# A change to a kernel

A Trainium2 kernel in raw Bass. Each change is traced through the code before it is run; then its result is given, and at the end why.

## The reference

~~~python
import numpy as np
import jax
import jax.numpy as jnp
def _softmax(x, axis=-1):
    return jax.nn.softmax(x, axis=axis)
def _gelu(x):
    return jax.nn.gelu(x, approximate=True)
def _silu(x):
    return jax.nn.silu(x)
def _sigmoid(x):
    return jax.nn.sigmoid(x)
def _layernorm(x, axis=-1, eps=1e-05):
    m = jnp.mean(x, axis=axis, keepdims=True)
    v = jnp.var(x, axis=axis, keepdims=True)
    return (x - m) / jnp.sqrt(v + eps)
def _scatter_add(tgt, idx, src, axis=0):
    return tgt.at[idx].add(src)
def _segment_sum(src, seg, n):
    return jax.ops.segment_sum(src, seg, n)
kernel_name = 'mk_gnn_ffn_d1_gnn_r8_ee8157'
def setup_inputs(seed: int=0):
    np.random.seed(seed)
    _w = jnp.asarray
    def _rec_inputs():
        import jax
        import jax.numpy as jnp
        _gk = jax.random.key(seed)
        x = -0.0002117 + 1 * jax.random.normal(jax.random.fold_in(_gk, 1), (6250, 256), jnp.float32)
        _s = jax.random.randint(jax.random.fold_in(_gk, 2), (100000,), 0, 6250, jnp.int32)
        _d = jax.random.randint(jax.random.fold_in(_gk, 3), (100000,), 0, 6250, jnp.int32)
        _loop = jnp.arange(6250, dtype=jnp.int32)
        src = jnp.concatenate([_s, _d, _loop])
        dst = jnp.concatenate([_d, _s, _loop])
        _o = jnp.argsort(dst, stable=True)
        src = src[_o]
        dst = dst[_o]
        return (x, src, dst)
    x, src, dst = _rec_inputs()
    def _L0_gnn_setup():
        import jax, jax.numpy as jnp
        import numpy as np
        N = 12500
        D = 256
        E = 400000
        key = jax.random.key(seed)
        ks = jax.random.split(key, 8)
        x = jax.random.normal(ks[0], (N, D), dtype=jnp.float32)
        edge_index = jax.random.randint(ks[1], (2, E), 0, N, dtype=jnp.int64)
        s = 1.0 / np.sqrt(D)
        W_l = jax.random.uniform(ks[2], (D, D), dtype=jnp.float32, minval=-s, maxval=s)
        b_l = jax.random.uniform(ks[3], (D,), dtype=jnp.float32, minval=-s, maxval=s)
        W_r = jax.random.uniform(ks[4], (D, D), dtype=jnp.float32, minval=-s, maxval=s)
        ln_gamma = jnp.ones((D,), dtype=jnp.float32)
        ln_beta = jnp.zeros((D,), dtype=jnp.float32)
        return {'x': x, 'edge_index': edge_index, 'W_l': W_l, 'b_l': b_l, 'W_r': W_r, 'ln_gamma': ln_gamma, 'ln_beta': ln_beta}
    _L0_gnn_all = _L0_gnn_setup()
    _L0_gnn_in = {k: v for k, v in _L0_gnn_all.items() if k in ('W_l', 'b_l', 'W_r', 'ln_gamma', 'ln_beta')}
    del _L0_gnn_all
    def _L0_ffn_setup():
        import jax, jax.numpy as jnp
        import numpy as np
        B, S, H, F, E, K = (8, 512, 256, 512, 16, 2)
        EPS = 1e-05
        key = jax.random.key(seed)
        ks = jax.random.split(key, 9)
        sc = 0.02
        return {'x': jax.random.normal(ks[0], (B, S, H), dtype=jnp.float32), 'gate_w': jax.random.normal(ks[1], (H, E), dtype=jnp.float32) * sc, 'gate_b': jnp.zeros((E,), dtype=jnp.float32), 'w1': jax.random.normal(ks[2], (E, H, F), dtype=jnp.float32) * sc, 'b1': jnp.zeros((E, F), dtype=jnp.float32), 'w2': jax.random.normal(ks[3], (E, F, H), dtype=jnp.float32) * sc, 'b2': jnp.zeros((E, H), dtype=jnp.float32), 'gamma': jnp.ones((H,), dtype=jnp.float32), 'beta': jnp.zeros((H,), dtype=jnp.float32)}
    _L0_ffn_all = _L0_ffn_setup()
    _L0_ffn_in = {k: v for k, v in _L0_ffn_all.items() if k in ('gate_w', 'gate_b', 'w1', 'b1', 'w2', 'b2', 'gamma', 'beta')}
    del _L0_ffn_all
    return {'x': x, 'src': src, 'dst': dst, 'L0_gnn_W_l': _L0_gnn_in['W_l'], 'L0_gnn_b_l': _L0_gnn_in['b_l'], 'L0_gnn_W_r': _L0_gnn_in['W_r'], 'L0_gnn_ln_gamma': _L0_gnn_in['ln_gamma'], 'L0_gnn_ln_beta': _L0_gnn_in['ln_beta'], 'L0_ffn_gate_w': _L0_ffn_in['gate_w'], 'L0_ffn_gate_b': _L0_ffn_in['gate_b'], 'L0_ffn_w1': _L0_ffn_in['w1'], 'L0_ffn_b1': _L0_ffn_in['b1'], 'L0_ffn_w2': _L0_ffn_in['w2'], 'L0_ffn_b2': _L0_ffn_in['b2'], 'L0_ffn_gamma': _L0_ffn_in['gamma'], 'L0_ffn_beta': _L0_ffn_in['beta']}
def reference(x, src, dst, L0_gnn_W_l, L0_gnn_b_l, L0_gnn_W_r, L0_gnn_ln_gamma, L0_gnn_ln_beta, L0_ffn_gate_w, L0_ffn_gate_b, L0_ffn_w1, L0_ffn_b1, L0_ffn_w2, L0_ffn_b2, L0_ffn_gamma, L0_ffn_beta):
    import jax
    import jax.numpy as jnp
    def _L0_gnn_ref(x, edge_index, W_l, b_l, W_r, ln_gamma, ln_beta):
        import jax, jax.numpy as jnp
        import numpy as np
        N = 12500
        D = 256
        E = 400000
        src, dst = (edge_index[0], edge_index[1])
        n = x.shape[0]
        msg_sum = jax.ops.segment_sum(x[src], dst, num_segments=n)
        deg = jax.ops.segment_sum(jnp.ones((src.shape[0],), x.dtype), dst, num_segments=n)
        agg = msg_sum / jnp.maximum(deg, 1.0)[:, None]
        f = agg @ W_l.T + b_l + x @ W_r.T
        f = jax.nn.gelu(f, approximate=False)
        mu = jnp.mean(f, axis=-1, keepdims=True)
        var = jnp.var(f, axis=-1, keepdims=True)
        f = (f - mu) * jax.lax.rsqrt(var + 1e-05) * ln_gamma + ln_beta
        return f + x
    def _L0_ffn_ref(x, gate_w, gate_b, w1, b1, w2, b2, gamma, beta):
        import jax, jax.numpy as jnp
        import numpy as np
        B, S, H, F, E, K = (8, 512, 256, 512, 16, 2)
        EPS = 1e-05
        gate_logits = x @ gate_w + gate_b
        topk_vals, topk_idx = jax.lax.top_k(gate_logits, K)
        topk_w = jax.nn.softmax(topk_vals, axis=-1)
        h = jax.nn.relu(jnp.einsum('bsh,ehf->bsef', x, w1) + b1)
        expert_out = jnp.einsum('bsef,efh->bseh', h, w2) + b2
        sel = jnp.take_along_axis(expert_out, topk_idx[:, :, :, None], axis=2)
        moe = jnp.sum(topk_w[..., None] * sel, axis=2)
        y = x + moe
        mu = jnp.mean(y, axis=-1, keepdims=True)
        var = jnp.var(y, axis=-1, keepdims=True)
        return (y - mu) / jnp.sqrt(var + EPS) * gamma + beta
    edge_index = jnp.stack([src, dst])
    x = x + _L0_gnn_ref(_layernorm(x, axis=-1), edge_index, L0_gnn_W_l, L0_gnn_b_l, L0_gnn_W_r, L0_gnn_ln_gamma, L0_gnn_ln_beta)
    x = x + _L0_ffn_ref(_layernorm(x, axis=-1)[None], L0_ffn_gate_w, L0_ffn_gate_b, L0_ffn_w1, L0_ffn_b1, L0_ffn_w2, L0_ffn_b2, L0_ffn_gamma, L0_ffn_beta)[0]
    return x
_drawn_inputs = setup_inputs
def setup_inputs(seed=0):
    import zlib
    import numpy as np
    out = dict(_drawn_inputs(seed))
    spreads = {'L0_gnn_ln_gamma': (1.0, 0.2),
     'L0_gnn_ln_beta': (0.0, 0.1),
     'L0_ffn_gate_b': (0.0, 0.375),
     'L0_ffn_b1': (0.0, 0.8),
     'L0_ffn_b2': (0.0, 0.352),
     'L0_ffn_gamma': (1.0, 0.2),
     'L0_ffn_beta': (0.0, 0.1)}
    factors = {'L0_ffn_w1': 2.961}
    for name, (base, spread) in spreads.items():
        noise = np.random.default_rng([zlib.crc32(name.encode()), seed]).standard_normal(out[name].shape)
        drawn = base * np.exp(spread * noise) if base else spread * noise
        out[name] = jnp.asarray(drawn.astype(out[name].dtype))
    for name, factor in factors.items():
        out[name] = (out[name] * factor).astype(out[name].dtype)
    return out
~~~

## The kernel

This version passes the check below. Parts that the changes do not touch are left out, as marked.

~~~python
from contextlib import ExitStack
import concourse.bass as bass
from concourse import mybir
F32 = mybir.dt.float32
I32 = mybir.dt.int32
ALU = mybir.AluOpType
ACT = mybir.ActivationFunctionType
AX = mybir.AxisListType
P = 128
EPS = 1e-5
class Tile:
    def __init__(self, i, c, unroll):
        self.i, self.c, self.unroll = i, c, unroll
        self.slot = c % 2
        self.n = unroll * i + c if isinstance(i, int) else i * unroll + c
    def __add__(self, k):
        return Tile(self.i, self.c + k, self.unroll)
    def inside(self, total):
        return not isinstance(self.i, int) or 0 <= self.n < total
    def slot_of(self, slots):
        return self.c % slots
    def uses(self, slots):
        assert self.unroll % slots == 0
        return self.i * (self.unroll // slots) + self.c // slots + 1
def pipelined(eng, total, before, after, step, unroll=2):
    first = -(-after // unroll) * unroll
    rounds = (total - before - first) // unroll
    for n in range(-before, first):
        step(Tile(0, n, unroll))
    with eng.Fori(0, rounds) as i:
        for c in range(unroll):
            step(Tile(i, first + c, unroll))
    for n in range(first + unroll * rounds, total + after):
        step(Tile(0, n, unroll))
def build(nc, x, src_t, dst_t, edges, heads, w_l, w_r, b_l, gamma1, beta1, gate_w, gate_b, w1, b1, w2, b2,
          gamma2, beta2, out):
    NODES, D = out.shape
    T = x.shape[0] // P
    CHUNKS = edges.shape[0]
    E, _, F = w1.shape
    KD, KF = D // P, F // P
    CPT = src_t.shape[1] // T
    MARGIN = 6
    RING, OHS = 11, 15
    PER_TILE = CPT + 2 * MARGIN
# ... lines 46 to 49 left out
    NI = -(-(CHUNKS + T - 1) // P) * P
    IC = NI // P
    B = 7
    NB = T // B
    assert T == B * NB and T % 2 == 1
    JPB = 3
    G0 = T // 2 + 1
    GROUPS = ((0, G0), (G0, T))
    JOBS = [-(-(2 * (b - a) * P + E * (P - 1)) // P) for a, b in GROUPS]
    JOB0 = (0, JOBS[0])
    MT = sum(JOBS)
    WITH_JOBS = T - JOBS[0] // JPB
    assert JOBS[0] == JPB * (T - WITH_JOBS) and WITH_JOBS % 2 == 1 and WITH_JOBS > G0 and JOBS[0] % 6 == 0
    LS, US = 3, 6
    LOOPED = G0 // US
    assert all(j > 6 + 12 * LOOPED for j in JOBS)
    DA = D + 1
    RS = D + 4
    xn_d = nc.dram_tensor("xn_d", [T * P, D], F32).ap()
    x1_d = nc.dram_tensor("x1_d", [T * P, D], F32).ap()
    xs_d = [nc.dram_tensor(f"xs{g}_d", [JOBS[g] * P, D], F32).ap() for g in range(2)]
    ys_d = [nc.dram_tensor(f"ys{g}_d", [JOBS[g] * P, D], F32).ap() for g in range(2)]
    tt_d = nc.dram_tensor("tt_d", [IC, P], I32).ap()
    with ExitStack() as ctx:
        def sb(name, cols, dt=F32):
            return ctx.enter_context(nc.sbuf_tensor(name, [P, cols], dt))
        def sem(name):
            return ctx.enter_context(nc.semaphore(name))
        bank = [ctx.enter_context(nc.psum_tensor(f"bank{i}", [P, 512], F32)) for i in range(8)]
        XN = T * D
        WORK = 30810
        big = sb("big", XN + WORK)
        xn2_all = big[:, 0:XN]
        cursor = [0]
        def part(base, cols):
            at = base + cursor[0]
            cursor[0] += cols
            assert base + cursor[0] <= (XN + WORK if base else XN)
            return big[:, at:at + cols]
# ... lines 89 to 92 left out
        src_all = part(XN, T * CPT).bitcast(I32)
        rel_all = part(XN, T * CPT)
        w2_base = cursor[0]
        dst_i = part(XN, T * CPT).bitcast(I32)
        first_node = part(XN, T * CPT)
        inside_ = part(XN, T * CPT)
        cursor[0] = w2_base
        w2_sb = part(XN, E * KF * D)
        job_base = cursor[0]
        w1_s = [part(XN, KD * F) for _ in range(LS)]
        b2_s = [part(XN, D) for _ in range(LS)]
        xs_s = [part(XN, D) for _ in range(LS)]
        xs_t = part(XN, D)
        h_t = [part(XN, F) for _ in range(2)]
        y_s = [part(XN, D) for _ in range(2)]
        TE = G0 * E
        cursor[0] = job_base
# ... lines 110 to 147 left out
        ident = sb("ident", P)
        below = sb("below", P)
        ones = sb("ones", P)
        zeros = sb("zeros", D)
        g2_sb = sb("g2_sb", D)
        be2_sb = sb("be2_sb", D)
        stats = sb("stats", T * 6)
        st = {n: sb(f"st_{n}", T) for n in ("sum", "dif", "var", "std", "mean", "rstd", "nmr")}
        item_no = sb("item_no", IC)
        item_c = sb("item_c", IC)
        item_ci = sb("item_ci", IC, I32)
        item_t = sb("item_t", IC)
        item_nt = sb("item_nt", IC)
        item_tc = sb("item_tc", IC)
# ... lines 162 to 167 left out
        pos_i = sb("pos_i", 2 * T, I32)
# ... lines 169 to 186 left out
        xs0_out = sem("xs0_out")
# ... lines 188 to 193 left out
        x1b_ready, x1b_out, w2_in, d_x1_in = [sem(n) for n in ("x1b_ready", "x1b_out", "w2_in", "d_x1_in")]
# ... lines 195 to 198 left out
        job_in = [sem(f"job_in{k}") for k in range(LS)]
        y_out = [sem(f"y_out{k}") for k in range(2)]
        xt_done, xst_ready, h_done, ht_ready, y_done, y_ready = [sem(n) for n in (
            "xt_done", "xst_ready", "h_done", "ht_ready", "y_done", "y_ready")]
        dy_in = [sem(f"dy_in{k}") for k in range(US)]
        dy_used, dvar_ready, dstd_ready, do_ready, d_out = [sem(n) for n in ("dy_used", "dvar_ready", "dstd_ready", "do_ready", "d_out")]
        EVEN = (B + 1) // 2
        block = ctx.enter_context(nc.Block())
        def is_even(eng):
            return eng.If(eng.value_load(flag_i[0:1, 0:1], min_val=0, max_val=P) >= P)
        def turn(eng, s, value):
            if isinstance(value, int):
                if value > 0:
                    eng.wait_ge(s, value)
            else:
                eng.wait_ge(s, value)
                eng.sem_inc(turns, 1)
        def stage_end(eng, k):
            eng.drain().then_inc(stage[k], 1)
            eng.wait_ge(stage[k], 5)
        def cols(t, n, width):
            return t[:, bass.ds(n * width, width)] if not isinstance(n, int) else t[:, n * width:(n + 1) * width]
        def rows3(t, n):
            r = t[bass.ds(n * (B * P), B * P), :] if not isinstance(n, int) else t[n * B * P:(n + 1) * B * P, :]
            return r.rearrange("(t p) d -> p t d", p=P)
        def by_tile(a):
            return a.rearrange("p (t d) -> p t d", d=D)
        def dram_rows(t, n, count=P):
            return t[bass.ds(n * P, count), :] if not isinstance(n, int) else t[n * P:n * P + count, :]
        def expert_of(eng, job):
            return eng.value_load(et_i[0:1, bass.ds(job.n, 1)] if not isinstance(job.n, int) else et_i[0:1, job.n:job.n + 1],
                                  min_val=0, max_val=E - 1)
        def dense_jobs(g, eng, step, others=None):
            start, end = JOB0[g], JOB0[g] + JOBS[g]
            for c in range(start, start + 6):
                step(Tile(0, c, 12), c == start, False)
            with eng.Fori(0, LOOPED) as i:
                for c in range(12):
                    step(Tile(i, start + 6 + c, 12), False, False)
                    if others:
                        others(i, c)
            for c in range(start + 6 + 12 * LOOPED, end):
                step(Tile(0, c, 12), False, c == end - 1)
        @block.sync
        def _(sp):
# ... lines 244 to 247 left out
            for dst, src in ((g2_sb, gamma2), (be2_sb, beta2), (g1_sb, gamma1), (be1_sb, beta1)):
                sp.dma_start(dst[:, :], src.to_broadcast([P, D])).then_inc(params_in, 16)
            sp.dma_start(bl_sb[0:1, :], b_l).then_inc(params_in, 16)
            sp.dma_start(gb_sb[0:1, :], gate_b).then_inc(params_in, 16)
# ... lines 252 to 256 left out
                sp.dma_start(rows3(xn_d, c), by_tile(cols(xn, c, B * D))).then_inc(xn_out, 16)
            sp.wait_ge(xn_out, 16 * NB)
            sp.wait_ge(tables_in, 16)
            sp.wait_ge(params_in, 16 * 9)
            stage_end(sp, 0)
            sp.dma_start(b1_sb[:, :], b1).then_inc(w2_in, 16)
            def w2_load():
                for e in range(E):
                    sp.dma_start(w2_sb.rearrange("p (e k h) -> p e k h", e=E, k=KF)[:, e],
                                 w2.rearrange("e (k p) h -> p e k h", p=P)[:, e]).then_inc(w2_in, 16)
            for g in range(2):
                sp.dma_start(xs_d[g].rearrange("(p m) d -> p m d", p=P),
                             zeros[:, :].rearrange("p (a d) -> p a d", a=1).to_broadcast([P, JOBS[g], D])).then_inc(xs0_out, 16)
            def node_load(n):
                turn(sp, nt_done, n)
                turn(sp, s_ready, n)
                sp.dma_start(nxn[:, :], dram_rows(xn_d, n)).then_inc(node_in, 16)
                sp.dma_start(nx[:, :], dram_rows(x, n)).then_inc(node_in, 16)
            def job_load(g, job):
                k = job.slot_of(LS)
                e = expert_of(sp, job)
                sp.dma_start(xs_s[k], dram_rows(xs_d[g], (job + -JOB0[g]).n)).then_inc(job_in[k], 16)
                sp.dma_start(b2_s[k], b2[bass.ds(e, 1), :].to_broadcast([P, D])).then_inc(job_in[k], 16)
                sp.dma_start(w1_s[k].rearrange("p (a k f) -> p a k f", a=1, k=KD),
                             w1[bass.ds(e, 1)].rearrange("e (k p) f -> p e k f", p=P)).then_inc(job_in[k], 16)
            def job_step(g, job, load=True):
                turn(sp, y_ready, job.n + 2)
                if load:
                    job_load(g, job + LS)
                sp.dma_start(dram_rows(ys_d[g], (job + -JOB0[g]).n), y_s[job.slot]).then_inc(y_out[job.slot], 16)
            def x1_store(n):
                turn(sp, x1b_ready, n + 1)
                sp.dma_start(dram_rows(x1_d, n), x1b_s[:, :]).then_inc(x1b_out, 16)
            def jobs_start(g):
                sp.wait_ge(routed, g + 1)
                a, b = GROUPS[g]
                sp.wait_ge(sc_out, 32 * b)
                for c in range(LS):
                    job_load(g, Tile(0, JOB0[g] + c, 12))
            with is_even(sp):
                sp.dma_start(nxn[:, :], dram_rows(xn_d, 0)).then_inc(node_in, 16)
                sp.dma_start(nx[:, :], dram_rows(x, 0)).then_inc(node_in, 16)
                w2_load()
                x1_store(0)
                with sp.Fori(1, WITH_JOBS - 1) as n:
                    node_load(n)
                    x1_store(n)
                node_load(WITH_JOBS - 1)
                jobs_start(0)
                def tile_step(t, jobs, loads):
                    job_step(0, jobs[0], loads[0])
                    node_load(t.n)
                    job_step(0, jobs[1], loads[0])
                    job_step(0, jobs[2], loads[1])
                    x1_store(t.n - 1)
                with sp.Fori(0, (T - WITH_JOBS) // 2 - 1) as i:
                    for c in range(2):
                        tile_step(Tile(i, WITH_JOBS + c, 2), [Tile(i, JPB * c + k, 2 * JPB) for k in range(JPB)], (True, True))
                for c in range(2):
                    tile_step(Tile(0, T - 2 + c, 2), [Tile(0, JOBS[0] - (2 - c) * JPB + k, 2 * JPB) for k in range(JPB)], (c == 0, c == 0))
                x1_store(T - 1)
            with sp.Else():
                sp.dma_start(head_i, heads.to_broadcast([P, CHUNKS])).then_inc(heads_in, 16)
                sp.wait_ge(ti_ready, 1)
                sp.dma_start(tt_d, item_ti[0:IC, :]).then_inc(ti_out, 16)
                sp.wait_ge(ti_out, 16)
# ... lines 323 to 325 left out
                stage_end(sp, 2)
                sp.dma_start(nxn[:, :], dram_rows(xn_d, 0)).then_inc(node_in, 16)
                sp.dma_start(nx[:, :], dram_rows(x, 0)).then_inc(node_in, 16)
                x1_store(0)
                with sp.Fori(1, T) as n:
                    node_load(n)
                    x1_store(n)
                stage_end(sp, 3)
                w2_load()
                jobs_start(0)
                dense_jobs(0, sp, lambda job, first, last: job_step(0, job, (job + LS).inside(JOBS[0])))
            for k in range(2):
                sp.wait_ge(y_out[k], 16 * (JOBS[0] // 2 + 1))
            sp.wait_ge(x1b_out, 16 * (T + 1))
            stage_end(sp, 4)
            jobs_start(1)
            def x1_load(block):
                sp.dma_start(by_tile(d_x1), x1_d[bass.ds(block * (US * P), US * P), :].rearrange("(t p) d -> p t d", p=P)).then_inc(d_x1_in, 16)
            x1_load(0)
            def result_out(block, c):
                if c == 11:
                    turn(sp, do_ready, block + 1)
                    x1_load(block + 1)
                    sp.dma_start(out[bass.ds(block * (US * P), US * P), :].rearrange("(t p) d -> p t d", p=P), by_tile(d_o)).then_inc(d_out, 16)
            dense_jobs(1, sp, lambda job, first, last: job_step(1, job, (job + LS).inside(MT)), result_out)
            for k in range(2):
                sp.wait_ge(y_out[k], 16 * ((MT + 1 - k) // 2 + 1))
            stage_end(sp, 5)
            with sp.Fori(LOOPED, T // US - 1) as block:
                turn(sp, do_ready, block + 1)
                x1_load(block + 1)
                sp.dma_start(out[bass.ds(block * (US * P), US * P), :].rearrange("(t p) d -> p t d", p=P), by_tile(d_o)).then_inc(d_out, 16)
            last = T // US
            sp.wait_ge(do_ready, last)
            sp.dma_start(d_x1[:, 0:D], x1_d[(T - 1) * P:T * P, :]).then_inc(d_x1_in, 16)
            sp.dma_start(out[(last - 1) * US * P:last * US * P, :].rearrange("(t p) d -> p t d", p=P), by_tile(d_o)).then_inc(d_out, 16)
            sp.wait_ge(do_ready, T // US + 1)
            sp.dma_start(out[(T - 1) * P:NODES, :], d_o[0:NODES - (T - 1) * P, 0:D]).then_inc(d_out, 16)
# ... lines 364 to 366 left out
        def _(pool):
            def count_up(t, pattern, base=0, channel_multiplier=0):
                return pool.iota(t, pattern=pattern, base=base, channel_multiplier=channel_multiplier, allow_small_or_imprecise_dtypes=True)
# ... lines 370 to 372 left out
            count_up(e_no[:, :], [[1, E]]).then_inc(consts_ready, 1)
            count_up(m_no[:, :], [[1, max(JOBS)]]).then_inc(consts_ready, 1)
            pool.memset(ident[:, :], 0.0).then_inc(consts_ready, 1)
            pool.memset(below[:, :], 1.0).then_inc(consts_ready, 1)
            pool.memset(ones[:, :], 1.0).then_inc(consts_ready, 1)
            pool.memset(zeros[:, :], 0.0).then_inc(consts_ready, 1)
            pool.wait_ge(consts_ready, 9)
            pool.affine_select(out=ident[:, :], in_=ident[:, :], compare_op=ALU.not_equal, fill=1.0, base=0,
# ... lines 381 to 384 left out
            def gather_tile(t):
                turn(pool, now_ready, 2 * t.n + 2)
                for j in range(CPT):
                    turn(pool, mme_done, t.n * PER_TILE + (ends[j - RING] if j >= RING else ends[j - RING + CPT] - PER_TILE))
                    k = j % RING
                    at = t.slot * CPT + j
                    pool.indirect_dma_start(rows[:, k * RS:k * RS + D], None, xn_d,
                                            bass.IndirectOffsetOnAxis(ap=src_now[:, at:at + 1], axis=0)).then_inc(rowse_in[k], 16)
            def scatter(g):
                pool.wait_ge(routed, g + 1)
                pool.wait_ge(xs0_out, 32)
                for n in range(*GROUPS[g]):
                    for c in range(2):
                        at = 2 * n + c
                        pool.indirect_dma_start(xs_d[g], bass.IndirectOffsetOnAxis(ap=pos_i[:, at:at + 1], axis=0),
                                                xn2_all[:, n * D:(n + 1) * D], None).then_inc(sc_out, 16)
            with is_even(pool):
                gather_tile(Tile(0, 0, 2))
                with pool.Fori(0, (WITH_JOBS - 1) // 2) as i:
                    gather_tile(Tile(i, 1, 2))
                    gather_tile(Tile(i, 2, 2))
# ... lines 406 to 409 left out
            with pool.Else():
# ... lines 411 to 413 left out
                for j in range(IC):
                    pool.indirect_dma_start(pairs_i[:, j * 2 * P:(j + 1) * 2 * P], None, edges,
                                            bass.IndirectOffsetOnAxis(ap=item_ci[:, j:j + 1], axis=0)).then_inc(pairs_in, 16)
                pool.wait_ge(pairs_in, 16 * IC)
                stage_end(pool, 1)
                with pool.Fori(0, NI // 16) as g:
                    for q in range(4):
                        turn(pool, idx_ready, 4 * g + q + 1)
                        for k in range(4 * q, 4 * q + 4):
                            pool.indirect_dma_start(rows_g[:, k * RS:k * RS + D], None, xn_d,
                                                    bass.IndirectOffsetOnAxis(ap=src_stage[:, k:k + 1], axis=0)).then_inc(rows_in[k], 16)
                stage_end(pool, 2)
                stage_end(pool, 3)
# ... lines 427 to 429 left out
            for n in range(T):
# ... lines 431 to 435 left out
                for c, slot in enumerate((d_y1, d_y2)):
                    at = 2 * n + c
                    pool.indirect_dma_start(slot[:, k * D:(k + 1) * D], None, ys_d[n >= G0],
                                            bass.IndirectOffsetOnAxis(ap=pos_i[:, at:at + 1], axis=0)).then_inc(dy_in[k], 16)
            stage_end(pool, 6)
        @block.scalar
        def _(act):
            act.wait_ge(var_ready, 1)
            act.activation(st["std"][:, :], st["var"][:, :], ACT.Sqrt).then_inc(std_ready, 1)
            act.wait_ge(norm_ready, 1)
            with act.Fori(0, NB) as i:
                for k in range(EVEN, B):
                    n = B * i + k
                    act.activation(cols(xn, n, D), cols(xn, n, D), ACT.Identity,
                                   scale=cols(st["rstd"], n, 1), bias=cols(st["nmr"], n, 1)).then_inc(xn_odd, 1)
            stage_end(act, 0)
            def node_act(piece, n):
# ... lines 453 to 467 left out
            def job_act(piece, job):
                if piece == "x":
                    turn(act, xt_done, job.n + 1)
                    act.activation(xs_t, bank[5][:, 0:D], ACT.Copy).then_inc(xst_ready, 1)
                elif piece == "relu":
                    e = expert_of(act, job)
                    turn(act, h_done, job.n + 1)
                    for f in range(KF):
                        ins = act.activation(h_t[job.slot][:, f * P:(f + 1) * P], bank[6][:, f * P:(f + 1) * P], ACT.Relu,
                                             bias=b1_sb[:, bass.ds(e * KF + f, 1)])
                    ins.then_inc(ht_ready, 1)
            def route_act(g):
                a, b = GROUPS[g]
                act.wait_ge(diff_ready, g + 1)
                act.activation(ed[:, a:b], v2[:, a:b], ACT.Exp).then_inc(exp_ready, 1)
            NODE_PIECES = ("t", "gelu", "std1", "std2", "keep")
            WITH_JOB_PIECES = (("x", 0), ("relu", 0), ("x", 1), "t", ("relu", 1), "gelu", "std1", ("x", 2), "std2", ("relu", 2), "keep")
            def stage_tile(t):
                turn(act, mme_done, (t.n - 1) * PER_TILE)
                act.activation(src_now[:, t.slot * CPT:(t.slot + 1) * CPT], cols(src_all, t.n, CPT), ACT.Copy).then_inc(now_ready, 1)
                act.activation(rel_now[:, t.slot * CPT:(t.slot + 1) * CPT], cols(rel_all, t.n, CPT), ACT.Copy).then_inc(now_ready, 1)
# ... lines 489 to 500 left out
                def tile_step(t, jobs, stage_next):
                    if stage_next:
                        stage_tile(t + 1)
                    for piece in WITH_JOB_PIECES:
                        if isinstance(piece, str):
                            node_act(piece, t.n - 1)
                        else:
                            job_act(piece[0], jobs[piece[1]])
# ... lines 509 to 546 left out
            def d_std_of(block, c):
                if c == 7:
                    turn(act, dvar_ready, block + 1)
                    act.activation(d_std[:, :], d_var[:, :], ACT.Sqrt).then_inc(dstd_ready, 1)
# ... lines 551 to 556 left out
        def _(pe):
# ... lines 558 to 615 left out
            def dense_pe(job, first, last):
                if first:
                    job_pe("xt", job)
                job_pe("h", job)
                if not last:
                    job_pe("xt", job + 1)
                if not first:
                    job_pe("y", job + -1)
                if last:
                    job_pe("y", job)
            def route_pe(g):
                a, b = GROUPS[g]
                pe.wait_ge(both_ready, g + 1)
                for m, mask in enumerate((below, ones)):
                    pe.matmul(bank[5 + m][:, 0:(b - a) * E], mask[:, :], both[:, 0:(b - a) * E], start=True, stop=True).then_inc(counts_done, 1)
            JOB_AT = {0: ("xt", 0), 2: ("h", 0), 5: ("y", 0), 9: ("xt", 1), 12: ("h", 1), 16: ("y", 1), 19: ("xt", 2), 22: ("h", 2), 26: ("y", 2)}
            PE_AT = {10: "transpose", 13: "linear", 24: "transpose2", 28: "gate"}
# ... lines 633 to 647 left out
            with is_even(pe):
# ... lines 649 to 653 left out
                pe.wait_ge(routed, 1)
                pe.wait_ge(w2_in, 16 * (E + 1))
                with pe.Fori(0, (T - WITH_JOBS) // 2) as i:
                    for c in range(2):
                        sum_tile(Tile(i, WITH_JOBS + c, 2), jobs=[Tile(i, JPB * c + k, 2 * JPB) for k in range(JPB)])
                for b in range(2):
                    pe.matmul(bank[b][:, 0:DA], zeros[:, 0:P], iota3[:, 0:DA], start=False, stop=True).then_inc(mme_done, 1)
                for piece in PE_AT.values():
                    node_pe(piece, T - 1)
            with pe.Else():
# ... lines 664 to 672 left out
                with pe.Fori(0, NI // 16) as g:
                    for k in range(16):
# ... lines 675 to 678 left out
                        pe.matmul(bank[k % 8][:, 0:DA], onehot_g[:, k * P:(k + 1) * P], rows_g[:, k * RS:k * RS + DA],
                                  start=True, stop=True).then_inc(mm_done, 1)
                stage_end(pe, 2)
                with pe.Fori(0, T) as n:
# ... lines 683 to 686 left out
                pe.wait_ge(routed, 1)
                pe.wait_ge(w2_in, 16 * (E + 1))
                dense_jobs(0, pe, dense_pe)
            stage_end(pe, 4)
# ... lines 691 to 696 left out
        def _(dve):
            def then(_):
                dve.drain()
            def var_of(stat, mv, var):
                then(dve.bn_aggr(mv, stat))
                return dve.tensor_scalar(var, mv[:, 1:2], EPS, None, ALU.add)
# ... lines 703 to 712 left out
            then(dve.tensor_tensor(inside_, inside_, first_node, ALU.mult))
            dve.tensor_reduce(out=flag_f[:, :], in_=inside_, axis=AX.X, op=ALU.min).then_inc(ok_ready, 1)
            for c in range(NB):
                dve.wait_ge(x_in[c], 16)
                with dve.Fori(0, B) as i:
                    dve.bn_stats(stats[:, bass.ds((i + c * B) * 6, 6)], xn[:, bass.ds((i + c * B) * D, D)])
            s = stats[:, :].rearrange("p (t s) -> p s t", s=6)
            dve.drain()
            dve.tensor_tensor(st["sum"][:, :], s[:, 1], s[:, 4], ALU.add)
            dve.tensor_tensor(st["dif"][:, :], s[:, 1], s[:, 4], ALU.subtract)
            then(dve.tensor_tensor(st["var"][:, :], s[:, 2], s[:, 5], ALU.add))
            then(dve.tensor_tensor(st["dif"][:, :], st["dif"][:, :], st["dif"][:, :], ALU.mult))
            then(dve.scalar_tensor_tensor(out=st["var"][:, :], in0=st["dif"][:, :], scalar=D / 4, in1=st["var"][:, :],
                                          op0=ALU.mult, op1=ALU.add))
            dve.tensor_scalar(st["var"][:, :], st["var"][:, :], 1.0 / D, EPS, ALU.mult, ALU.add).then_inc(var_ready, 1)
            dve.tensor_scalar(st["mean"][:, :], st["sum"][:, :], 0.5, None, ALU.mult)
            dve.wait_ge(std_ready, 1)
            then(dve.reciprocal(st["rstd"][:, :], st["std"][:, :]))
            then(dve.scalar_tensor_tensor(out=st["nmr"][:, :], in0=st["mean"][:, :], scalar=-1.0, in1=st["rstd"][:, :],
                                          op0=ALU.mult, op1=ALU.mult).then_inc(norm_ready, 1))
# ... lines 733 to 735 left out
                    dve.tensor_scalar(cols(xn, n, D), cols(xn, n, D), cols(st["mean"], n, 1), cols(st["rstd"], n, 1),
                                      ALU.subtract, ALU.mult).then_inc(xn_even, 1)
# ... lines 738 to 746 left out
            def node_dve(piece, n, total=None):
                if piece == "s":
                    turn(dve, node_in, 32 * n + 32)
                    then(dve.tensor_tensor(s_s[:, :], nx[:, :], nxn[:, :], ALU.add).then_inc(s_ready, 1))
                    dve.tensor_tensor(s_s[:, :], s_s[:, :], be1_sb[:, :], ALU.add)
                elif piece == "mean":
# ... lines 753 to 767 left out
                elif piece == "xn2":
# ... lines 769 to 772 left out
                    turn(dve, x1b_out, 16 * n + 16)
                    dve.tensor_tensor(x1b_s[:, :], x1_s[:, :], be2_sb[:, :], ALU.add).then_inc(x1b_ready, 1)
                elif piece == "xn2t":
                    turn(dve, xn2t_done, n + 1)
# ... lines 777 to 779 left out
                    dve.tensor_copy(cols(logits, n, E), bank[3][:, D:D + E]).then_inc(lg_ready, 1)
            DVE_AT = {5: "s", 8: "mean", 17: "stats1", 20: "x1", 23: "xn2", 26: "xn2t", 31: "logits"}
            order = list(DVE_AT.values())
            def job_dve(job):
                turn(dve, y_done, job.n + 1)
                turn(dve, y_out[job.slot], 16 * job.uses(2))
                dve.tensor_tensor(y_s[job.slot], bank[7][:, 0:D], b2_s[job.slot_of(LS)], ALU.add).then_inc(y_ready, 1)
            def route_dve(g):
                a, b = GROUPS[g]
                N = (b - a) * E
                def te(x):
                    return x[:, 0:N].rearrange("p (t e) -> p t e", e=E)
                def over_e(x):
                    return x.rearrange("p (t a) -> p t a", a=1).to_broadcast([P, b - a, E])
                def over_t(x):
                    return x.rearrange("p (a e) -> p a e", a=1).to_broadcast([P, b - a, E])
                for lg, v, i, oh in ((logits[:, a * E:b * E], v1, i1, oh1), (lg2, v2, i2, oh2)):
                    v, i = v[:, a:b], i[:, a:b]
                    then(dve.tensor_reduce(out=v, in_=te(lg), axis=AX.X, op=ALU.max))
                    then(dve.tensor_tensor(te(eq), te(lg), over_e(v), ALU.is_equal))
                    then(dve.scalar_tensor_tensor(out=te(cand), in0=te(eq), scalar=-float(E), in1=over_t(e_no[:, :]), op0=ALU.mult, op1=ALU.add))
                    then(dve.tensor_reduce(out=i, in_=te(cand), axis=AX.X, op=ALU.min))
                    then(dve.tensor_tensor(te(oh), te(cand), over_e(i), ALU.is_equal))
                    if oh is oh1:
                        then(dve.scalar_tensor_tensor(out=lg2[:, 0:N], in0=oh[:, 0:N], scalar=-3.0e38, in1=lg, op0=ALU.mult, op1=ALU.add))
                dve.tensor_tensor(both[:, 0:N], oh1[:, 0:N], oh2[:, 0:N], ALU.add).then_inc(both_ready, 1)
                dve.tensor_tensor(v2[:, a:b], v2[:, a:b], v1[:, a:b], ALU.subtract).then_inc(diff_ready, 1)
                dve.wait_ge(exp_ready, g + 1)
                then(dve.tensor_scalar(p1[:, a:b], ed[:, a:b], 1.0, None, ALU.add))
                then(dve.reciprocal(p1[:, a:b], p1[:, a:b]))
                dve.tensor_tensor(p2[:, a:b], ed[:, a:b], p1[:, a:b], ALU.mult)
                dve.wait_ge(counts_done, 2 * g + 2)
                for m, dst in enumerate((cum, tot)):
                    dve.tensor_copy(dst[:, 0:N], bank[5 + m][:, 0:N])
                dve.drain()
                for e in range(E):
                    dve.tensor_tensor_scan(te(inc)[:, :, e], ones[:, 0:b - a], te(tot)[:, :, e], 0.0, ALU.mult, ALU.add)
                dve.drain()
                then(dve.tensor_scalar(nt_i[:, :], inc[:, N - E:N], float(P - 1), None, ALU.add))
                then(dve.tensor_scalar(nt_i[:, :], nt_i[:, :], 7, None, ALU.arith_shift_right))
                then(dve.tensor_copy(nt_f[:, :], nt_i[:, :]))
                then(dve.tensor_tensor_scan(end_f[:, :], ones[:, 0:E], nt_f[:, :], 0.0, ALU.mult, ALU.add))
                then(dve.tensor_tensor(base_f[:, :], end_f[:, :], nt_f[:, :], ALU.subtract))
                then(dve.tensor_scalar(base_f[:, :], base_f[:, :], float(P), None, ALU.mult))
                then(dve.tensor_tensor(pos_all[:, 0:N], inc[:, 0:N], tot[:, 0:N], ALU.subtract))
                then(dve.tensor_tensor(pos_all[:, 0:N], pos_all[:, 0:N], cum[:, 0:N], ALU.add))
                then(dve.tensor_tensor(te(pos_all), te(pos_all), over_t(base_f[:, :]), ALU.add))
                for c, oh in enumerate((oh1, oh2)):
                    then(dve.tensor_tensor(prod[:, 0:N], oh[:, 0:N], pos_all[:, 0:N], ALU.mult))
                    then(dve.tensor_reduce(out=posf[:, 2 * a:2 * b].rearrange("p (t c) -> p t c", c=2)[:, :, c], in_=te(prod), axis=AX.X, op=ALU.add))
                dve.tensor_copy(pos_i[:, 2 * a:2 * b], posf[:, 2 * a:2 * b])
                M = JOBS[g]
                c3 = cmp_[0:1, 0:M * E].rearrange("p (m e) -> p m e", e=E)
                then(dve.tensor_tensor(c3, end_f[0:1, :].rearrange("p (a e) -> p a e", a=1).to_broadcast([1, M, E]),
                                       m_no[0:1, 0:M].rearrange("p (m a) -> p m a", a=1).to_broadcast([1, M, E]), ALU.is_le))
                then(dve.tensor_reduce(out=et_f[0:1, 0:M], in_=c3, axis=AX.X, op=ALU.add))
                then(dve.tensor_scalar(et_i[0:1, JOB0[g]:JOB0[g] + M], et_f[0:1, 0:M], float(E - 1), None, ALU.min))
                dve.sem_inc(routed, 1)
            JOB_AT = {10: 0, 19: 1, 29: 2}
            def onehots_of(t, first=False, jobs=None):
                turn(dve, now_ready, 2 * t.n + 2)
                for j in range(CPT):
# ... lines 842 to 848 left out
                    for m, side in enumerate(parts[j]):
                        at = (ends[j] - len(parts[j]) + m) % OHS
                        dve.tensor_scalar(onehot[:, at * P:(at + 1) * P], iota3[:, (side + 1) * P:(side + 2) * P],
                                          rel_now[:, t.slot * CPT + j:t.slot * CPT + j + 1], None, ALU.is_equal).then_inc(ohe_ready, 1)
            with is_even(dve):
                then(dve.memset(rows.rearrange("p (k r) -> p k r", r=RS)[:, :, D:D + 1], 1.0))
# ... lines 855 to 883 left out
                def make_onehots(q, item0):
                    for k in range(4):
                        dst = item_dst[:, bass.ds(item0 + k, 1)] if not isinstance(item0, int) else item_dst[:, item0 + k:item0 + k + 1]
                        s = 4 * q + k
                        dve.tensor_scalar(onehot_g[:, s * P:(s + 1) * P], iota3[:, P:2 * P], dst, None, ALU.is_equal).then_inc(oh_ready, 1)
                def accumulate(q, item0):
                    _, tiles = nc.values_load_multi_w_load_instructions(
                        tile_of_item[0:1, bass.ds(item0, 4)], engines=(mybir.EngineType.DVE,), min_val=0, max_val=T - 1)
                    turn(dve, mm_done, item0 + 20)
                    for k in range(4):
                        a = acc[:, bass.ds(tiles[k] * DA, DA)]
                        dve.tensor_tensor(a, a, bank[4 * (q % 2) + k][:, 0:DA], ALU.add).then_inc(acc_done, 1)
                        dve.drain()
# ... lines 897 to 911 left out
            def combine(block, k):
                n = block * US + k
                o = d_o[:, k * D:(k + 1) * D]
                turn(dve, dy_in[k], (block + 1) * 32)
                if k == 0:
                    turn(dve, d_out, (block + 1) * 16)
                then(dve.scalar_tensor_tensor(out=o, in0=d_y1[:, k * D:(k + 1) * D], scalar=cols(p1, n, 1), in1=cols(xn2_all, n, D), op0=ALU.mult, op1=ALU.add))
                then(dve.scalar_tensor_tensor(out=o, in0=d_y2[:, k * D:(k + 1) * D], scalar=cols(p2, n, 1), in1=o, op0=ALU.mult, op1=ALU.add).then_inc(dy_used, 1))
                dve.bn_stats(d_stat[:, 6 * k:6 * k + 6], o)
            def variances(tiles):
                dve.drain()
                for k in range(tiles):
                    dve.bn_aggr(d_mv[:, 2 * k:2 * k + 2], d_stat[:, 6 * k:6 * k + 6])
                dve.drain()
                dve.tensor_scalar(d_var[:, 0:tiles], d_mv[:, 0:2 * tiles].rearrange("p (b c) -> p b c", c=2)[:, :, 1], EPS, None, ALU.add).then_inc(dvar_ready, 1)
            def deviations(block):
                turn(dve, dstd_ready, block + 1)
                then(dve.reciprocal(d_rstd[:, :], d_std[:, :]))
            def results(block, ks, last):
                for k in ks:
                    o = d_o[:, k * D:(k + 1) * D]
                    dve.scalar_tensor_tensor(out=o, in0=o, scalar=d_mv[:, 2 * k:2 * k + 1], in1=g2_sb[:, :], op0=ALU.subtract, op1=ALU.mult)
                dve.drain()
                turn(dve, d_x1_in, (block + 1) * 16)
                for k in ks:
                    o = d_o[:, k * D:(k + 1) * D]
                    ins = dve.scalar_tensor_tensor(out=o, in0=o, scalar=d_rstd[:, k:k + 1], in1=d_x1[:, k * D:(k + 1) * D], op0=ALU.mult, op1=ALU.add)
                if last:
                    ins.then_inc(do_ready, 1)
            def beside_jobs(block, c):
                if c < US:
                    combine(block, c)
                elif c == US:
                    variances(US)
                elif c == 8:
                    deviations(block)
                    results(block, (0, 1), False)
                elif c == 9:
                    results(block, (2, 3), False)
                elif c == 10:
                    results(block, (4, 5), True)
# ... lines 953 to 966 left out
def kernel(**inputs):
# ... lines 968 to 976 left out
    experts, _, f = a["L0_ffn_w1"].shape
# ... lines 978 to 998 left out
    args = [nc.dram_tensor(name, v.shape, mybir.dt.from_np(v.dtype), kind="ExternalInput").ap() for name, v in arrays.items()]
    out = nc.dram_tensor("out", (nodes, d), F32, kind="ExternalOutput").ap()
# ... lines 1001 to 1004 left out
~~~

## The check

Each version is built for the chip and then run in the instruction-level simulator with its race detector on. The run must end, and the outputs must be finite and agree with the reference within bounds. A version can fail by a data race, a semaphore race, a deadlock, NaN or inf, wrong values, a read of memory that it has not written, or a refusal by the build. The simulator fills memory that was never written with NaN and refuses most reads of bytes that still belong to an earlier tile.

## Change 1, to the kernel above

~~~diff
--- before.py
+++ after.py
@@ -67,7 +67,7 @@
     RS = D + 4
     xn_d = nc.dram_tensor("xn_d", [T * P, D], F32).ap()
     x1_d = nc.dram_tensor("x1_d", [T * P, D], F32).ap()
-    xs_d = [nc.dram_tensor(f"xs{g}_d", [JOBS[g] * P, D], F32).ap() for g in range(2)]
+    xs_d = nc.dram_tensor("xs_d", [MT * P, D], F32).ap()
     ys_d = [nc.dram_tensor(f"ys{g}_d", [JOBS[g] * P, D], F32).ap() for g in range(2)]
     tt_d = nc.dram_tensor("tt_d", [IC, P], I32).ap()
     with ExitStack() as ctx:
@@ -77,7 +77,7 @@
             return ctx.enter_context(nc.semaphore(name))
         bank = [ctx.enter_context(nc.psum_tensor(f"bank{i}", [P, 512], F32)) for i in range(8)]
         XN = T * D
-        WORK = 30810
+        WORK = 30810 + 3 * D
         big = sb("big", XN + WORK)
         xn2_all = big[:, 0:XN]
         cursor = [0]
@@ -96,11 +96,13 @@
         dst_i = part(XN, T * CPT).bitcast(I32)
         first_node = part(XN, T * CPT)
         inside_ = part(XN, T * CPT)
+        stats = part(XN, T * 6)
+        st = {n: part(XN, T) for n in ("sum", "dif", "var", "std", "mean", "rstd", "nmr")}
         cursor[0] = w2_base
         w2_sb = part(XN, E * KF * D)
         job_base = cursor[0]
         w1_s = [part(XN, KD * F) for _ in range(LS)]
-        b2_s = [part(XN, D) for _ in range(LS)]
+        b2_s = [part(XN, D) for _ in range(2 * LS)]
         xs_s = [part(XN, D) for _ in range(LS)]
         xs_t = part(XN, D)
         h_t = [part(XN, F) for _ in range(2)]
@@ -151,8 +153,6 @@
         zeros = sb("zeros", D)
         g2_sb = sb("g2_sb", D)
         be2_sb = sb("be2_sb", D)
-        stats = sb("stats", T * 6)
-        st = {n: sb(f"st_{n}", T) for n in ("sum", "dif", "var", "std", "mean", "rstd", "nmr")}
         item_no = sb("item_no", IC)
         item_c = sb("item_c", IC)
         item_ci = sb("item_ci", IC, I32)
@@ -260,13 +260,16 @@
             sp.wait_ge(params_in, 16 * 9)
             stage_end(sp, 0)
             sp.dma_start(b1_sb[:, :], b1).then_inc(w2_in, 16)
-            def w2_load():
-                for e in range(E):
-                    sp.dma_start(w2_sb.rearrange("p (e k h) -> p e k h", e=E, k=KF)[:, e],
-                                 w2.rearrange("e (k p) h -> p e k h", p=P)[:, e]).then_inc(w2_in, 16)
-            for g in range(2):
-                sp.dma_start(xs_d[g].rearrange("(p m) d -> p m d", p=P),
-                             zeros[:, :].rearrange("p (a d) -> p a d", a=1).to_broadcast([P, JOBS[g], D])).then_inc(xs0_out, 16)
+            def w2_load(e):
+                sp.dma_start(w2_sb.rearrange("p (e k h) -> p e k h", e=E, k=KF)[:, bass.ds(e, 1)],
+                             w2[bass.ds(e, 1)].rearrange("e (k p) h -> p e k h", p=P)).then_inc(w2_in, 16)
+            ZEROS = MT // (WITH_JOBS - 1)
+            assert MT % (WITH_JOBS - 1) == 0
+            def xs_zero(n):
+                rows_n = ZEROS * P
+                to = xs_d[bass.ds(n * rows_n, rows_n), :] if not isinstance(n, int) else xs_d[n * rows_n:(n + 1) * rows_n, :]
+                sp.dma_start(to.rearrange("(p m) d -> p m d", p=P),
+                             zeros[:, :].rearrange("p (a d) -> p a d", a=1).to_broadcast([P, ZEROS, D])).then_inc(xs0_out, 16)
             def node_load(n):
                 turn(sp, nt_done, n)
                 turn(sp, s_ready, n)
@@ -275,15 +278,20 @@
             def job_load(g, job):
                 k = job.slot_of(LS)
                 e = expert_of(sp, job)
-                sp.dma_start(xs_s[k], dram_rows(xs_d[g], (job + -JOB0[g]).n)).then_inc(job_in[k], 16)
-                sp.dma_start(b2_s[k], b2[bass.ds(e, 1), :].to_broadcast([P, D])).then_inc(job_in[k], 16)
+                sp.dma_start(xs_s[k], dram_rows(xs_d, job.n)).then_inc(job_in[k], 16)
+                sp.dma_start(b2_s[job.slot_of(2 * LS)], b2[bass.ds(e, 1), :].to_broadcast([P, D])).then_inc(job_in[k], 16)
                 sp.dma_start(w1_s[k].rearrange("p (a k f) -> p a k f", a=1, k=KD),
                              w1[bass.ds(e, 1)].rearrange("e (k p) f -> p e k f", p=P)).then_inc(job_in[k], 16)
-            def job_step(g, job, load=True):
+            def next_load(g, job):
+                if (job + LS).inside(JOB0[g] + JOBS[g]):
+                    turn(sp, h_done, job.n + 1)
+                    job_load(g, job + LS)
+            def result_store(g, job):
                 turn(sp, y_ready, job.n + 2)
-                if load:
-                    job_load(g, job + LS)
                 sp.dma_start(dram_rows(ys_d[g], (job + -JOB0[g]).n), y_s[job.slot]).then_inc(y_out[job.slot], 16)
+            def dense_step(g, job):
+                next_load(g, job + 1)
+                result_store(g, job)
             def x1_store(n):
                 turn(sp, x1b_ready, n + 1)
                 sp.dma_start(dram_rows(x1_d, n), x1b_s[:, :]).then_inc(x1b_out, 16)
@@ -293,27 +301,37 @@
                 sp.wait_ge(sc_out, 32 * b)
                 for c in range(LS):
                     job_load(g, Tile(0, JOB0[g] + c, 12))
+                next_load(g, Tile(0, JOB0[g], 12))
             with is_even(sp):
                 sp.dma_start(nxn[:, :], dram_rows(xn_d, 0)).then_inc(node_in, 16)
                 sp.dma_start(nx[:, :], dram_rows(x, 0)).then_inc(node_in, 16)
-                w2_load()
                 x1_store(0)
-                with sp.Fori(1, WITH_JOBS - 1) as n:
+                with sp.Fori(1, 1 + E) as n:
                     node_load(n)
+                    xs_zero(n - 1)
+                    w2_load(n - 1)
                     x1_store(n)
+                with sp.Fori(1 + E, WITH_JOBS - 1) as n:
+                    node_load(n)
+                    xs_zero(n - 1)
+                    x1_store(n)
+                xs_zero(WITH_JOBS - 2)
                 node_load(WITH_JOBS - 1)
                 jobs_start(0)
-                def tile_step(t, jobs, loads):
-                    job_step(0, jobs[0], loads[0])
+                def job_step(job):
+                    result_store(0, job)
+                    next_load(0, job + 1)
+                def tile_step(t, jobs):
+                    job_step(jobs[0])
                     node_load(t.n)
-                    job_step(0, jobs[1], loads[0])
-                    job_step(0, jobs[2], loads[1])
+                    job_step(jobs[1])
+                    job_step(jobs[2])
                     x1_store(t.n - 1)
                 with sp.Fori(0, (T - WITH_JOBS) // 2 - 1) as i:
                     for c in range(2):
-                        tile_step(Tile(i, WITH_JOBS + c, 2), [Tile(i, JPB * c + k, 2 * JPB) for k in range(JPB)], (True, True))
+                        tile_step(Tile(i, WITH_JOBS + c, 2), [Tile(i, JPB * c + k, 2 * JPB) for k in range(JPB)])
                 for c in range(2):
-                    tile_step(Tile(0, T - 2 + c, 2), [Tile(0, JOBS[0] - (2 - c) * JPB + k, 2 * JPB) for k in range(JPB)], (c == 0, c == 0))
+                    tile_step(Tile(0, T - 2 + c, 2), [Tile(0, JOBS[0] - (2 - c) * JPB + k, 2 * JPB) for k in range(JPB)])
                 x1_store(T - 1)
             with sp.Else():
                 sp.dma_start(head_i, heads.to_broadcast([P, CHUNKS])).then_inc(heads_in, 16)
@@ -331,9 +349,13 @@
                     node_load(n)
                     x1_store(n)
                 stage_end(sp, 3)
-                w2_load()
+                with sp.Fori(0, E) as e:
+                    w2_load(e)
+                    xs_zero(e)
+                with sp.Fori(E, WITH_JOBS - 1) as n:
+                    xs_zero(n)
                 jobs_start(0)
-                dense_jobs(0, sp, lambda job, first, last: job_step(0, job, (job + LS).inside(JOBS[0])))
+                dense_jobs(0, sp, lambda job, first, last: dense_step(0, job))
             for k in range(2):
                 sp.wait_ge(y_out[k], 16 * (JOBS[0] // 2 + 1))
             sp.wait_ge(x1b_out, 16 * (T + 1))
@@ -347,7 +369,7 @@
                     turn(sp, do_ready, block + 1)
                     x1_load(block + 1)
                     sp.dma_start(out[bass.ds(block * (US * P), US * P), :].rearrange("(t p) d -> p t d", p=P), by_tile(d_o)).then_inc(d_out, 16)
-            dense_jobs(1, sp, lambda job, first, last: job_step(1, job, (job + LS).inside(MT)), result_out)
+            dense_jobs(1, sp, lambda job, first, last: dense_step(1, job), result_out)
             for k in range(2):
                 sp.wait_ge(y_out[k], 16 * ((MT + 1 - k) // 2 + 1))
             stage_end(sp, 5)
@@ -392,11 +414,11 @@
                                             bass.IndirectOffsetOnAxis(ap=src_now[:, at:at + 1], axis=0)).then_inc(rowse_in[k], 16)
             def scatter(g):
                 pool.wait_ge(routed, g + 1)
-                pool.wait_ge(xs0_out, 32)
+                pool.wait_ge(xs0_out, 16 * (WITH_JOBS - 1))
                 for n in range(*GROUPS[g]):
                     for c in range(2):
                         at = 2 * n + c
-                        pool.indirect_dma_start(xs_d[g], bass.IndirectOffsetOnAxis(ap=pos_i[:, at:at + 1], axis=0),
+                        pool.indirect_dma_start(xs_d, bass.IndirectOffsetOnAxis(ap=pos_i[:, at:at + 1], axis=0),
                                                 xn2_all[:, n * D:(n + 1) * D], None).then_inc(sc_out, 16)
             with is_even(pool):
                 gather_tile(Tile(0, 0, 2))
@@ -716,7 +738,7 @@
                 dve.wait_ge(x_in[c], 16)
                 with dve.Fori(0, B) as i:
                     dve.bn_stats(stats[:, bass.ds((i + c * B) * 6, 6)], xn[:, bass.ds((i + c * B) * D, D)])
-            s = stats[:, :].rearrange("p (t s) -> p s t", s=6)
+            s = stats.rearrange("p (t s) -> p s t", s=6)
             dve.drain()
             dve.tensor_tensor(st["sum"][:, :], s[:, 1], s[:, 4], ALU.add)
             dve.tensor_tensor(st["dif"][:, :], s[:, 1], s[:, 4], ALU.subtract)
@@ -783,7 +805,7 @@
             def job_dve(job):
                 turn(dve, y_done, job.n + 1)
                 turn(dve, y_out[job.slot], 16 * job.uses(2))
-                dve.tensor_tensor(y_s[job.slot], bank[7][:, 0:D], b2_s[job.slot_of(LS)], ALU.add).then_inc(y_ready, 1)
+                dve.tensor_tensor(y_s[job.slot], bank[7][:, 0:D], b2_s[job.slot_of(2 * LS)], ALU.add).then_inc(y_ready, 1)
             def route_dve(g):
                 a, b = GROUPS[g]
                 N = (b - a) * E
~~~

### Trace

1. The diff, hunk by hunk.
- `xs_d` becomes one DRAM tensor of `[MT * P, D]`. `ys_d` stays a list of two.
- `WORK` grows by `3 * D` columns.
- `stats` and `st` move into `big`, and the separate allocations go.
- `b2_s` goes from 3 to 6 slots.
- `w2_load` takes an expert index. `xs_zero(n)` replaces the two large zero DMAs on `xs0_out`.
- `job_load` reads `xs_d` at `job.n`. `job_step` is split into `next_load` (waits `h_done`) and `result_store` (waits `y_ready`).
- `jobs_start` also issues one `next_load`. The sync branches are rearranged.
- `scatter` waits `16 * (WITH_JOBS - 1)` and writes `xs_d`.
- The DVE reads `stats` as an AP and `b2_s` by `slot_of(2 * LS)`.

2. Constants. 6250 nodes give T=49, with B=7, NB=7 and G0=25. D=256, F=512, E=16, KD=2, KF=4.
JOBS[0] = ceil((6400+2032)/128) = 66 and JOBS[1] = ceil((6144+2032)/128) = 64, so MT=130.
WITH_JOBS = 49-22 = 27. ZEROS = 130/26 = 5, and the assert holds.

3. Does `big` still hold everything? The job area grows by three `b2_s` slots, 768 columns, which is exactly the growth of `WORK`. The moved tables take 294+343 = 637 columns after `inside_`, over a `w2_sb` of 16384 columns. The net SBUF growth is 131 columns, or 524 bytes a partition. The total cannot be formed from the printed lines.

4. Can `w2_load` overwrite `stats` or `st` while they are in use? ACT and DVE read them when normalising `xn`. The sync engine issues `w2_load` only after `stage_end(sp, 0)`, which waits for all five engines, each of which drains first. ACT's last printed use of `st["rstd"]` precedes `stage_end(act, 0)`. The end of the DVE's stage is left out. The bytes are written by `bn_stats` and the following operations before they are read, under the same names. Nothing printed contradicts the overlay.

5. Is all of `xs_d` zeroed, and does the count fit? In the even branch the first loop gives n-1 = 0..15, the second 16..24, and then comes `xs_zero(25)`. That is 26 DMAs of 640 rows, or 16640 = 130*128 rows. `xs0_out` reaches 416, which is the awaited value. Since it is the full total, the DMA page's warning about intermediate values of a shared semaphore does not bite. The odd branch zeroes 0..15 and 16..25, also 26. `w2_load` runs 16 times plus `b1`, so `w2_in` reaches 16*17, as the PE expects.

6. Shapes of `w2_load`: the destination is [128,1,4,256] and the source is `p e k h` with the same counts. Partitions are in dim 0. Legal in the same manner as the `w1` load.

7. Is a slot refilled too early? `next_load(g, job + 1)` waits for `h_done` >= job+2 and loads job+4.
- For job 0 it loads job 4 into slot 1, last used by job 1. Its `xs_s` and `w1_s` are read by "xt" and "h" of job 1; the skill says TensorE matmuls complete in program order, and "h" follows "xt".
- `b2_s` of job 4 uses slot 4, which is free. For job 2, job 6 goes to slot 0, whose reader is the add of job 0. `result_store(1)` has already waited for `y_ready` >= 3, which the add of job 1 gives if one initial increment exists, as the passing `job.n + 2` requires.
- In the even branch the store of job 2 comes first, so the order is stronger. The unrolls 6 and 12 are multiples of 6 and every engine numbers the jobs alike, so slots agree between engines.

8. Does the new wait deadlock? At the start, `next_load` of job 0 needs "h" of job 0, whose loads are issued.
In the even tile with jobs 0..2, `next_load` for job 3 waits for "h" of job 3, at position 2 of the next tile. Job 3 was loaded by `jobs_start`, and `node_load(27)` is already issued. `x1_store(26)` is issued after that wait and is needed first by DVE "xn2" at position 23 of that next tile. No cycle appears in the printed lines; `sum_tile` and `job_pe` are partly left out.
In the last trip jobs 60..65 load up to 65, and `inside(66)` stops 66. The looped part reaches job 59, loading 63. For group 1, `inside(130)` stops the last ones.

9. Do the scatter positions suit the merged tensor? In `route_dve(g)` the scan of `nt_f` starts at 0.0 for each group:
`base_f = (end_f - nt_f) * P`, so expert 0 has base 0 in group 0 and in group 1 alike. `pos_all` adds only `inc - tot + cum` and `base_f`, and `pos_i[:, 2 * a:2 * b]` is a plain copy. No JOB0[g]*P enters. Group 1's positions therefore lie in 0..8191.
`scatter(1)` writes `xs_d` at `bass.IndirectOffsetOnAxis(ap=pos_i[:, at:at + 1], axis=0)` with no base, so it hits rows 0..8191.
`job_load(1, job)` reads `dram_rows(xs_d, job.n)` with job.n = 66..129, which is rows 8448..16639.

10. Does something else put group 1's rows there? Could `pos_i` be shifted in an unseen line? The gather of `ys_d[n >= G0]` uses the same `pos_i`, and `result_store` writes `ys_d[1]` at `job + -JOB0[g]`, which is local. A shifted `pos_i` would break that gather, and `route_dve` is printed whole. So rows 8448 and up hold only what `xs_zero` wrote.
Each group 1 job (66, a middle one 100, last 129) computes on zeros: relu(b1) @ w2 + b2. These are finite and independent of the node. Tiles 25..48 receive wrong expert outputs, scaled by p1 and p2 and then normalised. `w1` is scaled by 2.961, and the missing `x @ w1` term is not small beside a `b1` spread of 0.8.

11. Is there also a race, since `scatter(1)` overwrites rows that group 0 jobs read? `scatter(1)` waits for `routed` >= 2. In the even branch, if `route_dve(1)` follows the DVE's group 0 adds, each add waited for `y_done`, which follows the PE's wait for that job's loads, so the reads are over. The place of `scatter(1)` and the odd branch's routing order are partly left out, so a race there is only possible. The zero rows are written, so neither NaN nor an unwritten read follows.

12. Weighing. The refill waits, zero counts and overlays close. The certain fault, on every schedule and in either branch, is that group 1 rows are scattered to group-local positions in a tensor read at global positions. The run should end with finite outputs that are wrong for nodes from 3200 on. A race over rows 0..8191 ranks below it as merely possible.

Verdict before the run: it gives wrong values (chance of passing: 3 in 100).

### Result

The version gave wrong values.

~~~text
output 0 (6250, 256): relative error 4.230e-02 (under 2e-2 is asked for); farthest at (3682, 100): -3.590407133102417 for -2.2361221313476562
~~~

## Trying a fix

Step 9 found it: node 3682 of the message is in tile 28, a group 1 tile, whose jobs read `xs_d` from row 8448. The missing `JOB0[g] * P` belongs in `base_f`; the `ys_d` store and gather share `pos_i`, so `ys_d[1]` must take the same numbering.

~~~diff
--- before.py
+++ after.py
@@ -69,5 +69,5 @@
     x1_d = nc.dram_tensor("x1_d", [T * P, D], F32).ap()
     xs_d = nc.dram_tensor("xs_d", [MT * P, D], F32).ap()
-    ys_d = [nc.dram_tensor(f"ys{g}_d", [JOBS[g] * P, D], F32).ap() for g in range(2)]
+    ys_d = [nc.dram_tensor(f"ys{g}_d", [(JOB0[g] + JOBS[g]) * P, D], F32).ap() for g in range(2)]
     tt_d = nc.dram_tensor("tt_d", [IC, P], I32).ap()
     with ExitStack() as ctx:
@@ -289,5 +289,5 @@
             def result_store(g, job):
                 turn(sp, y_ready, job.n + 2)
-                sp.dma_start(dram_rows(ys_d[g], (job + -JOB0[g]).n), y_s[job.slot]).then_inc(y_out[job.slot], 16)
+                sp.dma_start(dram_rows(ys_d[g], job.n), y_s[job.slot]).then_inc(y_out[job.slot], 16)
             def dense_step(g, job):
                 next_load(g, job + 1)
@@ -843,5 +843,5 @@
                 then(dve.tensor_tensor_scan(end_f[:, :], ones[:, 0:E], nt_f[:, :], 0.0, ALU.mult, ALU.add))
                 then(dve.tensor_tensor(base_f[:, :], end_f[:, :], nt_f[:, :], ALU.subtract))
-                then(dve.tensor_scalar(base_f[:, :], base_f[:, :], float(P), None, ALU.mult))
+                then(dve.tensor_scalar(base_f[:, :], base_f[:, :], float(P), float(JOB0[g] * P), ALU.mult, ALU.add))
                 then(dve.tensor_tensor(pos_all[:, 0:N], inc[:, 0:N], tot[:, 0:N], ALU.subtract))
                 then(dve.tensor_tensor(pos_all[:, 0:N], pos_all[:, 0:N], cum[:, 0:N], ALU.add))
~~~

Group 1 positions become 8448 to 16639, exact in fp32, and match its loads, stores and gathers; group 0 adds zero. No SBUF, instruction or semaphore count changes. `ys_d[1]` gains 8448 unwritten DRAM rows that no index names; a check treating the gather as reading the whole tensor could object. Keeping two `ys_d` tensors avoids overlap between group 0 gathers and group 1 stores. A pass is likely. Chance of passing: 88 in 100.

The patched version passed the check.

The pass confirms that one base for group 1's rows closes the fault and that `ys_d[1]` can hold rows nobody writes; the patched version was not run on a chip. Of the two accesses to `ys_d`, only the gather reads `pos_i`; the store numbers its rows by the job, and the two must agree. By rows, one merged `ys_d` in the new numbering would not overlap either: group 0 gathers stay below row 8448, and group 1 stores start there. The patch cures the fault, adds no wait and keeps the merged `xs_d`. It gives up DRAM: 8448 rows of `ys_d[1]` stay unused. A second index table for the scatter, with `pos_i` left local, was another way. No hunk ran alone.

## Why change 1 failed

The rule comes from the code: writer and reader of one tensor must number rows from the same base. Before the change each group had its own `xs_d[g]`, so the local rows of `pos_i` and the read at `job + -JOB0[g]` agreed. The mistake is pure addressing and independent of timing, so a chip would misplace group 1's rows too. No chip run was made.

The trace in hindsight. The verdict was right. Step 9 decided it, and step 10 closed the way out, since the gather from `ys_d[n >= G0]` needed the same local `pos_i`; that is also why the patch had to move the `ys_d` store. Recounted: 66 and 64 jobs, 26 zero DMAs of 640 rows, a count of 416, and 131 columns of net growth. Steps 4, 8 and 11 rested partly on left-out lines, and step 7 on an assumed initial `y_ready` increment. The patched version keeps the overlay, the six `b2_s` slots and the `h_done` refill waits, so its pass supports steps 3, 4, 7 and 8, as far as the branch that the inputs take exercises them; which branch that is, the output does not show. The possible race of step 11 was not reported, and in the patched version `scatter(1)` writes from row 8448 on, past all rows that group 0 jobs read.

To carry over. When per-group buffers are merged into one tensor, check that every writer and every reader numbers rows from the same base, including index tables computed elsewhere, such as `pos_i`, that the change leaves untouched.
